# A change to a kernel

A Trainium2 kernel in raw Bass. Each change is traced through the code before it is run; then its result is given, and at the end why.

## The inputs

From the reference program:

~~~python
kernel_name = 'mk_xattn_ffn_d4_seqx_r8_5d6018'
~~~

The reference program's inputs, by name, type and shape:

~~~text
x: float32 [2, 512, 128]
ctx_768: float32 [2, 77, 96]
mask_BxS_bf1: bool [2, 512]
mask_BxS2_bf1: bool [2, 77]
mask_BxS2_bk0: bool [2, 77]
L0_xattn_Wq: float32 [128, 128]
L0_xattn_Wk: float32 [96, 128]
L0_xattn_Wv: float32 [96, 128]
L0_xattn_W_film_in: float32 [128, 256]
L0_xattn_b_film_in: float32 [256]
L0_xattn_W_film_out: float32 [128, 256]
L0_xattn_b_film_out: float32 [256]
L0_xattn_g_norm_in: float32 [128]
L0_xattn_b_norm_in: float32 [128]
L0_xattn_g_norm_out: float32 [128]
L0_xattn_b_norm_out: float32 [128]
L0_xattn_g_ffn: float32 [128]
L0_xattn_b_ffn: float32 [128]
L0_xattn_W1: float32 [128, 512]
L0_xattn_b1: float32 [512]
L0_xattn_W2: float32 [512, 128]
L0_xattn_b2: float32 [128]
L0_xattn_log_dt: float32 [128]
L0_xattn_A_re: float32 [128, 64]
L0_xattn_A_im: float32 [128, 64]
L0_xattn_C_re: float32 [128, 64]
L0_xattn_C_im: float32 [128, 64]
L0_xattn_D_skip: float32 [128]
L0_xattn_mod_gate: float32 []
L0_ffn_Wq: float32 [128, 1024]
L0_ffn_bq: float32 [1024]
L0_ffn_Wk: float32 [128, 1024]
L0_ffn_bk: float32 [1024]
L0_ffn_Wv: float32 [128, 1024]
L0_ffn_bv: float32 [1024]
L0_ffn_Wr: float32 [128, 16]
L0_ffn_br: float32 [16]
L0_ffn_Wo: float32 [256, 128]
L0_ffn_bo: float32 [128]
L1_xattn_Wq: float32 [128, 128]
L1_xattn_Wk: float32 [128, 96]
L1_xattn_Wv: float32 [128, 96]
L1_xattn_Wo: float32 [128, 128]
L1_ffn_signatures_raw: float32 [64, 128]
L1_ffn_knot_values: float32 [8]
L1_ffn_temperature: float32 [1]
L1_ffn_compress_w1: float32 [128, 32]
L1_ffn_compress_b1: float32 [32]
L1_ffn_compress_w2: float32 [32, 2]
L1_ffn_compress_b2: float32 [2]
L1_ffn_spline_w1: float32 [64, 2, 16]
L1_ffn_spline_b1: float32 [64, 16]
L1_ffn_spline_w2: float32 [64, 16, 1]
L1_ffn_spline_b2: float32 [64, 1]
L1_ffn_directions: float32 [64, 128]
L1_ffn_norm_gamma: float32 [128]
L1_ffn_norm_beta: float32 [128]
L1_ffn_output_scale: float32 [1]
L2_xattn_ln_x_g: float32 [96]
L2_xattn_ln_x_b: float32 [96]
L2_xattn_ln_l_g: float32 [128]
L2_xattn_ln_l_b: float32 [128]
L2_xattn_qn_g: float32 [64]
L2_xattn_kn_g: float32 [64]
L2_xattn_Wq: float32 [128, 128]
L2_xattn_Wkv: float32 [256, 96]
L2_xattn_Wlkv: float32 [256, 128]
L2_xattn_Wo: float32 [128, 128]
L2_xattn_bo: float32 [128]
L2_ffn_router_w: float32 [8, 128]
L2_ffn_expert_bias: float32 [8]
L2_ffn_w1: float32 [8, 256, 128]
L2_ffn_w3: float32 [8, 256, 128]
L2_ffn_w2: float32 [8, 128, 256]
L2_ffn_sw1: float32 [2, 256, 128]
L2_ffn_sw3: float32 [2, 256, 128]
L2_ffn_sw2: float32 [2, 128, 256]
L3_xattn_Wq: float32 [128, 1024]
L3_xattn_Wk: float32 [96, 1024]
L3_xattn_Wv: float32 [96, 1024]
L3_xattn_Wo: float32 [1024, 128]
L3_xattn_bo: float32 [128]
L3_ffn_W_fc: float32 [512, 128]
L3_ffn_ln_w: float32 [512]
L3_ffn_ln_b: float32 [512]
L3_ffn_W_proj: float32 [128, 512]
~~~

## The kernel

This version passes the check below. Parts that the changes do not touch are left out, as marked.

~~~python
import numpy as np
import concourse.bass as bass
from concourse import mybir
from contextlib import ExitStack
F32 = mybir.dt.float32
U32 = mybir.dt.uint32
I32 = mybir.dt.int32
U8 = mybir.dt.uint8
ALU = mybir.AluOpType
ACT = mybir.ActivationFunctionType
AX = mybir.AxisListType
P = 128
NB, S, D = 2, 512, 128
NT = NB * S // P
TB = S // P
NC, DC = 77, 96
# ... lines 17 to 19 left out
LA, LB = 32, 16
# ... lines 21 to 31 left out
MAGIC = 1.5 * 2.0 ** 23
NEVER = -3.0e38
MASKED = 1.0e30
PACKS = {
# ... lines 36 to 40 left out
    "cols": [("g_ffn", 1), ("b_ffn", 1), ("b1", HID0 // P), ("wf", 4), ("alt", 1), ("quarter", 1), ("sgn", 1),
             ("off2", 1), ("cb1", 1), ("lnl_g", 1), ("lnl_b", 1), ("qn", 1), ("kn", 1), ("ln3w", 4), ("ln3b", 4),
             ("bq2", HF), ("bk2", HF), ("eps", 1), ("half", 4 * NT), ("br_col", 1), ("euler", 1), ("logdt", 1),
             ("qturn", 1), ("oturn", 1)],
    "small0": [("wr", HF), ("wo0", 2 * D)],
    "s4": [("are", D), ("aim", D), ("cre", D), ("cim", D)],
    "dft": [("cos", 4 * S), ("sin", 4 * S)],
    "ffn0": [("w1", HID0), ("w2", HID0)],
    "head0": [("wqkv", HF * 4 * DF)],
    "l1": [("wq1", D), ("wk1", DC), ("wv1", DC), ("wo1T", D), ("sigT", NTL), ("cw1", CMP), ("cw2", 2), ("tab", TABW)],
    "l2": [("ctxr", NB * DC), ("wq2T", D), ("wlkvT", 2 * D), ("wkvT", 2 * D), ("wo2T", H2 * D), ("router", NE)],
    "moe": [("moe", (NE + NSH) * 3 * HE)],
    "l3": [("wqT3", H3 * D3), ("wk3", H3 * D3), ("wv3", H3 * D3), ("wo3", 8 * D)],
# ... lines 54 to 60 stand in the diff
def program(nc, A, out):
    ctx = ExitStack()
    with ctx:
        def sb(name, *shape, dt=F32):
            return ctx.enter_context(nc.sbuf_tensor(name, list(shape), dt))
        def sem(name):
            return ctx.enter_context(nc.semaphore(name))
        bank = [ctx.enter_context(nc.psum_tensor(f"bank{i}", [P, 512], F32)) for i in range(8)]
        arenaA, arenaB = sb("arenaA", P, 12288), sb("arenaB", P, 14592)
        def part(region, at, *shape):
            n = int(np.prod(shape))
            v = region[:, at:at + n]
            if len(shape) == 1:
                return v
            names = "abcd"[:len(shape)]
            return v.rearrange(f"p ({' '.join(names)}) -> p {' '.join(names)}", **dict(zip(names, shape)))
        packed, loaded, V = {}, {}, {}
# ... lines 78 to 95 left out
        xn = sb("xn", P, NT, D)
        xnT = sb("xnT", P, TOK)
        tmp = sb("tmp", P, NT, D)
        tmp2 = sb("tmp2", P, NT, D)
# ... lines 100 to 107 left out
        ident, quarter = V["ident"], V["quarter"]
# ... lines 109 to 117 left out
        kern_act = sem("kern_act")
# ... lines 119 to 125 left out
        s4_act = sem("s4_act")
        s4_pool = sem("s4_pool")
        w3_vec = sem("w3_vec")
# ... lines 129 to 131 left out
            def link(self, ins):
                self.n += 1
                ins.then_inc(self.s, 1)
                self.eng.wait_ge(self.s, self.n)
# ... lines 136 to 139 left out
        def bm(row, n):
            return row.unsqueeze(1).broadcast_to([row.shape[0], n, row.shape[1]])
# ... lines 142 to 156 left out
        def vec_normalise(dve, i, src, dst):
            for b, r in enumerate(halves()):
                dve.wait_ge(ln_rstd, NB * i + b + 1)
                for t in range(r.start, r.stop):
                    nc.vector.tensor_scalar(dst[:, t, :], src[:, t, :], mv[:, t, 0:1], rstd[:, t:t + 1],
                                            ALU.subtract, ALU.mult).then_inc(ln_done, 1)
# ... lines 163 to 168 left out
        def act_turned(act, n, scale=None, bias=None):
# ... lines 170 to 191 left out
        film = part(arenaA, 0, NT, 4, D)
        xk = part(arenaA, 8192, TB, 3, D)
        yc = part(arenaA, 4096, 4, 2, NB * D)
        kf = part(arenaA, 6144, 4, 2, D)
        pr = part(arenaA, 7168, 4, NB * D)
        kny = sb("kny", 1, D)
# ... lines 198 to 204 stand in the diff
        am_ready, am_turned, amT_ready, film_mm, film_ready = sem("am_ready"), sem("am_turned"), sem("amT_ready"), sem("film_mm"), sem("film_ready")
        x2_ready = sem("x2_ready")
# ... lines 207 to 235 stand in the diff
            for k in ("moe", "l3"):
                sp.dma_start(packed[k], A[k]).then_inc(loaded[k][0], 16)
        def pe_ctx0(pe):
            pe.wait_ge(*loaded["ctx"])
# ... lines 240 to 242 left out
            pe.wait_ge(s4_vec, 2)
# ... lines 244 to 249 left out
        def act_ctx0(act):
            act.wait_ge(ctx0_mm, 1)
            nc.scalar.copy(kT0[:], bank[2][:, 0:NB * NC]).then_inc(ctx0_copy, 1)
            act.wait_ge(ctx0_mm, 2)
            nc.scalar.copy(vT0[:], bank[3][:, 0:NB * NC]).then_inc(ctx0_copy, 1)
            for h in range(H0):
                act.wait_ge(ctx0_mm, 3 + h)
                nc.scalar.copy(f0[:, :, h, :], bank[4 + h][:, 0:NB * NC].rearrange("p (b k) -> p b k", b=NB)).then_inc(ctx0_copy, 1)
            for b in range(NB):
                act.wait_ge(ctx0_mm, 3 + H0 + b)
                nc.scalar.copy(vfilm[0:NC, b, :], bank[2 + b][0:NC, :]).then_inc(ctx0_copy, 1)
        def pe_scores0(pe):
            for t in range(NT):
# ... lines 263 to 266 left out
                if t >= 4:
                    pe.wait_ge(s0_copy, t - 3)
                nc.tensor.matmul(bank[2 + t % 4][:, 0:H0 * NC], xnT[:, t * P:(t + 1) * P],
                                 f0[:, t // TB].rearrange("p h k -> p (h k)"), start=True, stop=True).then_inc(s0_mm, 1)
        def vec_scores0(dve, st):
            dve.wait_ge(masks_ready, 1)
            for t in range(NT):
                dve.wait_ge(s0_mm, t + 1)
                nc.vector.tensor_tensor(s0[:, t], bank[2 + t % 4][:, 0:H0 * NC].rearrange("p (h k) -> p h k", h=H0),
                                        bm(maskb[:, 0, t // TB, :], H0), ALU.add).then_inc(s0_copy, 1)
            dve.wait_ge(s0_copy, NT)
            for t in range(NT):
                for k in range(KEEP // 8):
                    for h in range(H0):
                        src = s0[:, t, h, :] if k == 0 else r0[:, t, h, :]
                        ins = nc.vector.max(top0[:, t, h, 8 * k:8 * k + 8], src)
                    st.link(ins)
                    for h in range(H0):
                        src = s0[:, t, h, :] if k == 0 else r0[:, t, h, :]
                        ins = nc.vector.match_replace(r0[:, t, h, :], top0[:, t, h, 8 * k:8 * k + 8], src, NEVER)
                    if k == KEEP // 8 - 1:
                        ins.then_inc(top_ready, 1)
                    else:
                        st.link(ins)
        def pool_shift0(pool):
            for t in range(NT):
                pool.wait_ge(top_ready, t + 1)
                nc.gpsimd.tensor_tensor(e0[:, t], s0[:, t], bc(top0[:, t, :, 0], P, H0, NC), ALU.subtract).then_inc(shifted0, 1)
        def act_exp0(act):
            for t in range(NT):
                act.wait_ge(shifted0, t + 1)
                nc.scalar.activation(e0[:, t], e0[:, t], ACT.Exp, scale=float(1.0 / np.sqrt(np.float32(DH0)))).then_inc(exp0, 1)
# ... lines 299 to 312 left out
        def pe_film(pe):
# ... lines 314 to 318 left out
            pe.wait_ge(bias_rows, 16 * (NB + 1))
            for t in range(NT):
                if t % TB == 0:
                    pe.wait_ge(amT_ready, t // TB + 1)
                if t >= 4:
                    pe.wait_ge(film_ready, t - 3)
                nc.tensor.matmul(bank[2 + t % 4][:], amT[:, t * P:(t + 1) * P], vfilm[:, t // TB, :],
                                 start=True, stop=True).then_inc(film_mm, 1)
        def act_film(act, st):
            act.wait_ge(ones_set, 1)
            for b in range(NB):
                act.wait_ge(am_turned, b + 1)
                nc.scalar.copy(amT[0:NC, b * S:(b + 1) * S], bank[b][0:NC, :]).then_inc(amT_ready, 1)
            for t in range(NT):
                act.wait_ge(film_mm, t + 1)
                src = bank[2 + t % 4][:].rearrange("p (f s d) -> p f s d", f=2, s=2)
                dst = film[:, t].rearrange("p (f s) d -> p f s d", f=2)
                nc.scalar.activation(dst[:, :, 0], src[:, :, 0], ACT.Identity, scale=V["gate"], bias=1.0)
                nc.scalar.activation(dst[:, :, 1], src[:, :, 1], ACT.Copy, scale=V["gate"]).then_inc(film_ready, 1)
        def pool_masks(pool, st):
# ... lines 339 to 342 left out
            st.link(nc.gpsimd.tensor_scalar(maskb[:], maskb[:], 1.0, MASKED, ALU.subtract, ALU.mult))
            nc.gpsimd.tensor_scalar(tmask[:], tmask[:], 1.0 / H0, None, ALU.mult).then_inc(masks_ready, 1)
        dtc, dtd = sb("dtc", P, 1), q[6]
        def pool_dt(pool):
            pool.wait_ge(*loaded["cols"])
            nc.gpsimd.tensor_tensor(dtc[:], V["euler"], V["logdt"], ALU.pow).then_inc(s4_pool, 1)
        def vec_dt(dve):
            dve.wait_ge(s4_pool, 1)
            dve.wait_ge(*loaded["ctx"])
            nc.vector.tensor_scalar(dtd, ident, dtc[:], float(P), ALU.mult, ALU.mult).then_inc(s4_vec, 1)
        def pe_dt(pe):
# ... lines 354 to 370 stand in the diff
            L(tt(aim[:], dtb[:], V["aim"], ALU.mult))
            L(ts(ang[:], aim[:], float(1.0 / (2.0 * np.pi)), None, ALU.mult))
            L(ts(q[1][:], ang[:], MAGIC, MAGIC, ALU.add, ALU.subtract))
# ... lines 374 to 384 stand in the diff
            L(tt(b, V["aim"], V["aim"], ALU.mult))
            L(tt(a, a, b, ALU.add))
            L(Vv.reciprocal(inv, a))
            dve.wait_ge(s4_act, 3)
            L(ts(a, em1, -1.0, 1.0, ALU.mult, ALU.add))
            L(Vv.reciprocal(b, a))
            L(stt(em1, em1, 2.0, b, ALU.mult, ALU.mult))
            L(stt(a, s1, 2.0, s1, ALU.mult, ALU.mult))
            L(tt(b, em1, a, ALU.mult))
            L(tt(b, em1, b, ALU.subtract))
            L(tt(b, b, a, ALU.subtract))
# ... lines 396 to 409 left out
            L(tt(d, V["cim"], a, ALU.mult))
            L(tt(b, b, d, ALU.add))
            L(ts(be[:], b, -2.0, None, ALU.mult))
            dve.wait_ge(s4_act, 6)
            L(tt(gg4[:], gg4[:], bc(al[:], P, D, LB), ALU.mult))
            dve.wait_ge(s4_act, 7)
            L(tt(sG, sG, bc(be[:], P, D, LB), ALU.mult))
            L(tt(gg4[:], gg4[:], sG, ALU.add))
            dve.wait_ge(s4_act, 8)
            tt(gg4[:], gg4[:], eG, ALU.mult).then_inc(s4_vec, 1)
        def pool_s4(pool):
# ... lines 421 to 426 stand in the diff
        def act_s4(act):
            A_ = nc.scalar.activation
            act.wait_ge(s4_vec, 3)
            A_(q[0][:], are[:], ACT.Tanh, scale=0.5).then_inc(s4_act, 1)
            act.wait_ge(s4_vec, 4)
            A_(q[1][:], ang[:], ACT.Sin, scale=0.5 * TURN).then_inc(s4_act, 1)
            A_(q[2][:], ang[:], ACT.Sin, scale=TURN).then_inc(s4_act, 1)
            act.wait_ge(s4_vec, 5)
# ... lines 435 to 440 stand in the diff
            A_(sG, rGs, ACT.Sin, scale=-TURN, bias=V["oturn"]).then_inc(s4_act, 1)
            act.wait_ge(s4_pool, 3)
            A_(eG, eG, ACT.Exp).then_inc(s4_act, 1)
# ... lines 444 to 546 stand in the diff
            for b in range(NB):
                pe.wait_ge(ln_T, NB * 1 + b + 1)
                for c in range(4):
                    if n >= 4:
                        pe.wait_ge(ff_gelu, n - 3)
                    nc.tensor.matmul(bank[2 + n % 4][:], V["w1"][:, c * P:(c + 1) * P], xnT[:, b * S:(b + 1) * S],
                                     start=True, stop=True).then_inc(ff_mm, 1)
                    n += 1
            for b in range(NB):
                pe.wait_ge(ff_gelu, 4 * b + 4)
                for q4 in range(TB):
# ... lines 558 to 608 left out
        def pe_route(pe):
            for b in range(NB):
                pe.wait_ge(ln_T, NB * 2 + b + 1)
                nc.tensor.matmul(bank[2 + b][0:HF, :], wr, xnT[:, b * S:(b + 1) * S], start=True, stop=True).then_inc(route_pe, 1)
            pe.wait_ge(route_vec, 1)
            nc.tensor.transpose(bank[4][0:NB, 0:HF], dist[:], ident[0:HF, 0:HF]).then_inc(route_pe, 1)
        def vec_route(dve, st):
# ... lines 616 to 620 left out
            Vv.tensor_scalar(dist[:], dist[:], 1.0 / S, V["br_col"][0:HF], ALU.mult, ALU.add).then_inc(route_vec, 1)
            dve.wait_ge(route_pe, 3)
            st.link(Vv.tensor_reduce(gmax[:], bank[4][0:NB, 0:HF], AX.X, ALU.max))
            Vv.tensor_scalar(dt2[:], bank[4][0:NB, 0:HF], gmax[:], None, ALU.subtract).then_inc(route_vec, 1)
# ... lines 625 to 636 left out
            dve.wait_ge(*loaded["head0"])
# ... lines 638 to 648 left out
        def pe_qkv0(pe):
            n = 0
            for b in range(NB):
                pe.wait_ge(heads_ready, b + 1)
                for pair in range(2):
                    for w in range(2):
                        if n >= 4:
                            pe.wait_ge(qk_ready, n - 3)
                        nc.tensor.matmul(bank[2 + n % 4][:], wsel[:, b, w, 2 * pair:2 * pair + 2, :].rearrange("p j c -> p (j c)"),
                                         xnT[:, b * S:(b + 1) * S], start=True, stop=True).then_inc(qk_mm, 1)
# ... lines 659 to 811 left out
        def act_fold1(act):
            act.wait_ge(fold1_mm, 1)
            nc.scalar.copy(a1[:], bank[2][0:DC, 0:D]).then_inc(fold1_copy, 1)
            act.wait_ge(fold1_mm, 2)
            nc.scalar.copy(bm1[:], bank[3][0:DC, 0:D]).then_inc(fold1_copy, 1)
            act.wait_ge(fold1_mm, 3)
            nc.scalar.copy(m1[:], bank[2][:, 0:NB * NC]).then_inc(fold1_copy, 1)
            act.wait_ge(fold1_mm, 4)
            nc.scalar.copy(vw1[:], bank[3][0:NC, 0:NB * D].rearrange("p (b d) -> p b d", b=NB)).then_inc(fold1_copy, 1)
# ... lines 821 to 962 left out
        def act_l1f(act):
            for b in range(NB):
                act.wait_ge(l1f_pe, b + 3)
                nc.scalar.activation(hT1[:, b * S:(b + 1) * S], bank[4 + b][0:CMP, :], ACT.Gelu, bias=V["cb1"][0:CMP]).then_inc(l1f_act, 1)
            act.wait_ge(l1f_vec, 1)
            nc.scalar.activation(sc1[:], sc1[:], ACT.Exp, scale=-1.0).then_inc(l1f_act, 1)
# ... lines 969 to 972 left out
            for b in range(NB):
                act.wait_ge(l1f_pe, b + 6)
                nc.scalar.copy(ohT[:, b * S:(b + 1) * S], bank[b][0:NTL, :]).then_inc(l1f_act, 1)
            for m in range(NT // 2):
                act.wait_ge(l1f_pe, m + 8)
                nc.scalar.copy(got[:, 2 * m:2 * m + 2, :], bank[2 + m][:, 0:2 * TABW].rearrange("p (k n) -> p k n", k=2)).then_inc(l1f_act, 1)
# ... lines 979 to 998 left out
        def vec_l1f(dve, st):
# ... lines 1000 to 1006 left out
            Vv.tensor_tensor(comp[:], bank[6][:, 0:2 * NT].rearrange("p (t c) -> p t c", c=2), bm(V["cb2"], NT), ALU.add).then_inc(l1f_vec, 1)
# ... lines 1008 to 1086 left out
        c2_mm, c2_copy = sem("c2_mm"), sem("c2_copy")
# ... lines 1088 to 1092 left out
        def vec_c2_moments(dve, st):
            dve.wait_ge(*loaded["l2"])
# ... lines 1095 to 1105 left out
        def vec_c2_norm(dve, st):
            cr = V["ctxr"][0:NC].rearrange("p (b d) -> p b d", b=NB)
            dve.wait_ge(c2_powers, 1)
            for b in range(NB):
                ins = nc.vector.tensor_scalar(cn2[:, b, :], cr[:, b, :], mvc[:, b, 0:1], rdc[:, b:b + 1], ALU.subtract, ALU.mult)
            st.link(ins)
# ... lines 1112 to 1118 stand in the diff
            ins.then_inc(c2_mm, 1)
            pe.wait_ge(c2_copy, 1)
            for b in range(NB):
                ins = nc.tensor.matmul(bank[7][0:NC, b * 2 * D:(b + 1) * 2 * D], cnT2[:, b * NC:(b + 1) * NC], V["wkvT"][0:DC], start=True, stop=True)
            ins.then_inc(c2_mm, 1)
        def act_c2(act):
            act.wait_ge(c2_mm, 1)
            nc.scalar.copy(cnT2[:], bank[6][0:DC, 0:NB * NC]).then_inc(c2_copy, 1)
            act.wait_ge(c2_mm, 2)
            nc.scalar.copy(kvc[:], bank[7][0:NC, :].rearrange("p (b n) -> p b n", b=NB)).then_inc(c2_copy, 1)
        def vec_c2_squares(dve, st):
            dve.wait_ge(c2_copy, 2)
# ... lines 1131 to 1148 left out
        def act_c2_keys(act):
            act.wait_ge(c2_mm, 3)
            nc.scalar.activation(kcT[:], bank[6][:, 0:NB * NC].rearrange("p (b k) -> p b k", b=NB), ACT.Copy, scale=V["kn"]).then_inc(c2_copy, 1)
        def vec_latents(dve):
            dve.wait_ge(twice_ready, 2)
            for t in range(NT):
                nc.vector.tensor_scalar(tmp2[:, t, :], xn[:, t, :], mv2[:, t:t + 1], None, ALU.mult).then_inc(lat_done, 1)
# ... lines 1156 to 1162 left out
                nc.tensor.matmul(bank[2 + t % 4][:, 0:3 * D], xnT[:, t * P:(t + 1) * P], packed["l2"][:, at:at + 3 * D],
                                 start=True, stop=True).then_inc(qkv2_mm, 1)
# ... lines 1165 to 1170 left out
        def act_qkv2(act):
            for t in range(NT):
                act.wait_ge(qkv2_mm, t + 1)
                nc.scalar.copy(qkv2[:, t, :], bank[2 + t % 4][:, 0:3 * D]).then_inc(qkv2_copy, 1)
            for w, (dst, g) in enumerate(((qT2, V["qn"]), (kT2, V["kn"]))):
                for b in range(NB):
                    act.wait_ge(qk2_turned, 2 * w + b + 1)
                    nc.scalar.activation(dst[:, b * S:(b + 1) * S], bank[2 * w + b][:], ACT.Copy, scale=g).then_inc(qkT2_ready, 1)
# ... lines 1179 to 1203 left out
        def pe_attend2(pe):
            pe.wait_ge(c2_copy, 3)
# ... lines 1206 to 1214 left out
            for n in range(NU2 + 5):
                if n < NU2:
# ... lines 1217 to 1220 left out
                    nc.tensor.matmul(bank[n % 3][:], qT2[r, t * P:(t + 1) * P], kT2[r, b * S:(b + 1) * S], start=True, stop=True).then_inc(a2_mm, 1)
                m = n - 2
                if 0 <= m < NU2:
# ... lines 1224 to 1230 left out
                    nc.tensor.transpose(bank[3][0:NC, 0:P], pb2[:, m % 3, KL:KL + NC], ident).then_inc(a2_turned, 1)
# ... lines 1232 to 1283 left out
        def act_attend2(act):
            for n in range(NU2 + 4):
                if n < NU2:
# ... lines 1287 to 1292 left out
                    nc.scalar.activation(pb2[:, n % 3, KL:KL + NC], sc2[t // TB][:, ctx_unit(n) % (TB * H2), :], ACT.Exp, bias=nm2[:, n:n + 1],
                                         scale=D2 ** -0.5, accum_out=rsb[:, t, h:h + 1]).then_inc(a2_exp, 1)
                m = n - 2
                if 0 <= m < NU2:
# ... lines 1297 to 1299 left out
                    nc.scalar.copy(pT2[0:NC, m % 3, TB * P:(TB + 1) * P], bank[3][0:NC, 0:P]).then_inc(p2_act, 1)
                if n >= 4 and n % 2 == 0 and (n - 4) // 2 < NT:
# ... lines 1302 to 1305 left out
                    nc.scalar.copy(oT2[:, t % 2], bank[6 + t % 2][0:D2, 0:2 * P]).then_inc(oT2_ready, 1)
# ... lines 1307 to 1315 left out
        def pe_moe(pe):
# ... lines 1317 to 1321 left out
            pe.wait_ge(*loaded["moe"])
            for n in range(4 * NX + 2):
                if n < 4 * NX:
# ... lines 1325 to 1328 left out
                    nc.tensor.matmul(bank[n % 2][:], w[:, c * P:(c + 1) * P], xnT[:, b * S:(b + 1) * S], start=True, stop=True).then_inc(up_mm, 1)
# ... lines 1330 to 1350 left out
        def vec_moe(dve, st):
# ... lines 1352 to 1357 left out
            Vv.tensor_tensor(e2x[:], m8[:, :, 1], m8[:, :, 0], ALU.subtract).then_inc(lg_diff, 1)
# ... lines 1359 to 1370 left out
            for n in range(4 * NX + 4):
# ... lines 1372 to 1378 left out
                if n >= 4 and n % 2 == 0:
# ... lines 1380 to 1384 left out
                    if e < NE:
                        for q4 in range(TB):
                            t = b * TB + q4
                            ins = Vv.scalar_tensor_tensor(X[:, t, :], bank[4 + m % 3][:, q4 * P:(q4 + 1) * P], cw[:, t, e:e + 1], X[:, t, :],
                                                          ALU.mult, ALU.add)
                    else:
                        ins = Vv.tensor_tensor(X[:, b * TB:(b + 1) * TB, :], bank[4 + m % 3][:].rearrange("p (q d) -> p q d", d=D),
                                               X[:, b * TB:(b + 1) * TB, :], ALU.add)
# ... lines 1393 to 1399 stand in the diff
        pT3 = part(arenaB, 2464, 2, CK3, P)
        mx3, sm3 = sb("mx3", P, 2, H3), sb("sm3", P, 2, H3)
        kv3_mm, kv3_copy, f3_mm, f3_copy, vw3_out, vw3_in = sem("kv3_mm"), sem("kv3_copy"), sem("f3_mm"), sem("f3_copy"), [sem("vw3_out_even"), sem("vw3_out_odd")], sem("vw3_in")
        s3_mm, s3_shift, s3_exp, s3_norm, s3_turned, pT3_ready, y3_mm, x3_added = (
            sem(n) for n in ("s3_mm", "s3_shift", "s3_exp", "s3_norm", "s3_turned", "pT3_ready", "y3_mm", "x3_added"))
        def pe_fold3(pe, first, last):
            for c in range(first, last):
# ... lines 1407 to 1414 left out
                for i in range(2):
                    r = slice(D3 * i, D3 * (i + 1))
                    nc.tensor.matmul(bank[4 + i][:, 0:NB * NC], V["wqT3"][r, cc], k3[r, c % 2, :], start=True, stop=True).then_inc(f3_mm, 1)
# ... lines 1418 to 1421 left out
        def act_fold3(act, first, last):
            for c in range(first, last):
                act.wait_ge(kv3_mm, 2 * c + 1)
                nc.scalar.copy(k3[:, c % 2, :], bank[2][:, 0:NB * NC]).then_inc(kv3_copy, 1)
                act.wait_ge(kv3_mm, 2 * c + 2)
                nc.scalar.copy(v3[:, c % 2, :], bank[3][:, 0:NB * NC]).then_inc(kv3_copy, 1)
                for i in range(2):
                    act.wait_ge(f3_mm, 4 * c + 2 * i + 1)
                    nc.scalar.activation(f3[:, :, 2 * c + i, :], bank[4 + i][:, 0:NB * NC].rearrange("p (b k) -> p b k", b=NB), ACT.Copy,
                                         scale=D3 ** -0.5).then_inc(f3_copy, 1)
# ... lines 1432 to 1434 left out
                    nc.scalar.copy(vws[0:NC, c % 2, i], bank[6 + i][0:NC, 0:NB * D].rearrange("p (b d) -> p b d", b=NB)).then_inc(f3_copy, 1)
        def sync_fold3(sp):
            for c in range(H3 // 2):
                sp.wait_ge(f3_copy, 4 * c + 4)
                for i in range(2):
                    h = 2 * c + i
                    for b in range(NB):
                        sp.dma_start(A["vw_scratch"][b, h * NC:(h + 1) * NC, :], vws[0:NC, c % 2, i, b]).then_inc(vw3_out[c % 2], 16)
            for c in range(2):
                sp.wait_ge(vw3_out[c], 16 * H3)
            full = HK3 // P
            for b in range(NB):
                sp.dma_start(vw3[:, b, 0:full, :], A["vw_scratch"][b, 0:full * P, :].rearrange("(c p) d -> p c d", p=P)).then_inc(vw3_in, 16)
                sp.dma_start(vw3[0:HK3 - full * P, b, full, :], A["vw_scratch"][b, full * P:HK3, :]).then_inc(vw3_in, 16)
# ... lines 1449 to 1481 left out
        def act_attend3(act):
            for n in range(NT + 1):
# ... lines 1484 to 1487 left out
                if 0 <= t < NT:
                    for g in range(3):
# ... lines 1490 to 1492 left out
                        if g < 2:
                            nc.scalar.copy(pT3[:, t % 2, 4 * g:4 * g + 4, :], bank[3 + g][:].rearrange("p (c q) -> p c q", q=P)).then_inc(pT3_ready, 1)
                        else:
                            nc.scalar.copy(pT3[:, t % 2, 8, :], bank[5][:, 0:P])
                            nc.scalar.copy(pT3[0:LASTW, t % 2, 9, :], bank[5][0:LASTW, P:2 * P]).then_inc(pT3_ready, 1)
        def vec_attend3(dve, st):
            Vv = nc.vector
            for n in range(NT + 3):
                if n < NT:
                    if n >= 2:
                        dve.wait_ge(s3_turned, 3 * (n - 1))
                    for i, (h0, h1) in enumerate(HB3):
# ... lines 1505 to 1507 left out
                        Vv.tensor_tensor(p3[:, n % 2, h0:h1, :], s, bc(mx3[:, n % 2, h0:h1], P, h1 - h0, NC), ALU.subtract).then_inc(s3_shift, 1)
# ... lines 1509 to 1513 left out
                if 0 <= t < NT:
# ... lines 1515 to 1517 left out
                    Vv.tensor_tensor(X[:, t, :], bank[6 + t % 2][:, 0:P], tmp[:, t, :], ALU.add).then_inc(x3_added, 1)
# ... lines 1519 to 1525 left out
        wsum_mm, tern_ready = sem("wsum_mm"), sem("tern_ready")
        h3_mm, g3_ready, mv3_ready, rd3_ready, g3_norm, g3_turned, g3T_dve, g3T_act, y4_mm, x4_added = (
            sem(n) for n in ("h3_mm", "g3_ready", "mv3_ready", "rd3_ready", "g3_norm", "g3_turned", "g3T_dve", "g3T_act", "y4_mm", "x4_added"))
        def vec_weights3(dve):
            dve.wait_ge(*loaded["l3f"])
            for i in range(2):
                ins = nc.vector.tensor_reduce(wsum[:, i:i + 1], tern[i], AX.X, ALU.add, apply_absolute_value=True)
            ins.then_inc(w3_vec, 1)
        def pe_weights3(pe):
            pe.wait_ge(w3_vec, 1)
            nc.tensor.matmul(bank[7][:, 0:2], V["avg"], wsum[:], start=True, stop=True).then_inc(wsum_mm, 1)
        def vec_gamma3(dve, st):
            dve.wait_ge(wsum_mm, 1)
            st.link(nc.vector.tensor_scalar(wgam[:], bank[7][:, 0:2], 1.0 / HID3, 1e-6, ALU.mult, ALU.add))
            nc.vector.reciprocal(wgam[:], wgam[:]).then_inc(w3_vec, 1)
        def pool_ternary3(pool, st):
            G = nc.gpsimd
            pool.wait_ge(w3_vec, 2)
            pool.wait_ge(kern_pe, 4)
            for i in range(2):
                st.link(G.tensor_scalar(ternb, tern[i], wgam[:, i:i + 1], -0.5, ALU.mult, ALU.is_lt))
                st.link(G.tensor_scalar(tern[i], tern[i], wgam[:, i:i + 1], 0.5, ALU.mult, ALU.is_gt))
                ins = G.tensor_tensor(tern[i], tern[i], ternb, ALU.subtract)
# ... lines 1549 to 1579 left out
        def act_l3f(act):
            for n in range(NT + 3):
# ... lines 1582 to 1587 left out
                if 0 <= t < NT:
# ... lines 1589 to 1591 left out
                    for c in range(2):
                        ins = nc.scalar.activation(g3T[:, t % 3, c * P:(c + 1) * P], bank[4 + 2 * (t % 2)][:, c * P:(c + 1) * P], ACT.Identity,
                                                   scale=V["ln3w"][:, c:c + 1], bias=V["ln3b"][:, c:c + 1])
# ... lines 1595 to 1600 left out
        def vec_l3f(dve, st):
            Vv = nc.vector
            for n in range(NT + 4):
# ... lines 1604 to 1608 left out
                if 0 <= t < NT:
# ... lines 1610 to 1612 left out
                    Vv.tensor_scalar(g3n[:, t % 3, :], g3[:, t % 3, :], mv3[:, t, 0:1], rd3[:, t:t + 1], ALU.subtract, ALU.mult).then_inc(g3_norm, 1)
# ... lines 1614 to 1628 left out
        def _(sp):
            sync_loads(sp)
            if LAST_STAGE >= 7:
                sync_fold3(sp)
            sp.wait_ge(final_stage_done, 1)
            sp.dma_start(out.rearrange("b (q p) d -> p (b q) d", p=P), X[:]).then_inc(stored, 16)
            sp.wait_ge(stored, 16)
        @block.tensor
        def _(pe):
            pe_dt(pe)
            pe_ctx0(pe)
# ... lines 1640 to 1651 stand in the diff
                pe_turn(pe, ln_done, NT * 3, xn)
                pe_route(pe)
                pe_qkv0(pe)
                pe_attend0(pe)
            if LAST_STAGE >= 3:
                pe_turn(pe, ln_done, NT * 4, xn)
                pe_l1x(pe)
            if LAST_STAGE >= 4:
                pe_turn(pe, ln_done, NT * 5, xn)
# ... lines 1661 to 1665 left out
            if LAST_STAGE >= 6:
                pe_turn(pe, ln_done, NT * 8, xn)
                pe_moe(pe)
            if LAST_STAGE >= 7:
                pe_turn(pe, ln_done, NT * 9, xn)
                pe_attend3(pe)
            if LAST_STAGE >= 8:
                pe_turn(pe, ln_done, NT * 10, xn)
                pe_l3f(pe)
        @block.scalar
        def _(act):
# ... lines 1677 to 1689 stand in the diff
            if LAST_STAGE >= 2:
                act_turned(act, 2)
                act_route(act)
                act_qk0(act)
# ... lines 1694 to 1713 left out
        @block.gpsimd
        def _(pool):
            st = Steps(pool, pool_step)
            pool_dt(pool)
# ... lines 1718 to 1727 stand in the diff
            if LAST_STAGE >= 2:
                pool_rstd(pool, st, 3)
                pool_bias(pool, 3, V["bo0"], bias_added)
            if LAST_STAGE >= 3:
# ... lines 1732 to 1746 left out
                pool_bias(pool, 9, V["bo3"], bias_added)
            if LAST_STAGE >= 8:
                pool_rstd(pool, st, 10)
                pool_l3f(pool, st)
# ... lines 1751 to 1776 stand in the diff
            vec_normalise(dve, 1, xt, tmp2)
            vec_ffn0(dve, st)
            vec_moments(dve, st, 2, xt)
            vec_normalise(dve, 2, xt, tmp2)
            dve.wait_ge(ln_done, NT * 3)
            vec_affine_add(dve, st, tmp2, V["g_out"], V["b_out"])
            if LAST_STAGE >= 2:
                vec_moments(dve, st, 3, X)
                vec_normalise(dve, 3, X, xn)
# ... lines 1786 to 1825 left out
def _packed(I):
# ... lines 1827 to 1832 left out
    def chunks(a):
        return a.reshape(-1, P, a.shape[1]).transpose(1, 0, 2).reshape(P, -1)
    ang = 2.0 * np.pi * (np.outer(np.arange(S), np.arange(S)) % (2 * S)) / (2 * S)
    row, col = {}, {}
    it = {
# ... lines 1838 to 1863 left out
        "are": np.tile(I["L0_xattn_A_re"].T, (2, 1)), "aim": np.tile(I["L0_xattn_A_im"].T, (2, 1)),
# ... lines 1865 to 1896 left out
def kernel(**inputs):
# ... lines 1898 to 1901 left out
    A = {}
    for name, a in arrays.items():
        A[name] = nc.dram_tensor(f"in_{name}_dram", a.shape, mybir.dt.from_np(a.dtype), kind="ExternalInput").ap()
    A["vw_scratch"] = nc.dram_tensor("vw_scratch", (NB, HK3, D), F32, kind="Internal").ap()
# ... lines 1906 to 1909 left out
~~~

## The check

Each version is built for the chip and then run in the instruction-level simulator with its race detector on. The run must end, and the outputs must be finite and agree with the reference within bounds. A version can fail by a data race, a semaphore race, a deadlock, NaN or inf, wrong values, a read of memory that it has not written, or a refusal by the build. The simulator fills memory that was never written with NaN and refuses most reads of bytes that still belong to an earlier tile.

## Change 1, to the kernel above

~~~diff
--- before.py
+++ after.py
@@ -54,7 +54,7 @@
     "l3f": [("wfcT", HID3), ("wpT", HID3)],
 }
 WIDTH = {k: sum(n for _, n in v) for k, v in PACKS.items()}
-LOADS = [("ctx", "rows", "cols"), ("s4",), ("dft",), ("ffn0", "small0", "l1", "l2", "l3f"), ("head0",), ("moe", "l3")]
+LOADS = [("cols", "ctx"), ("rows",), ("l2", "l3f", "l1"), ("s4",), ("dft",), ("ffn0", "small0"), ("head0",), ("moe", "l3")]
 LAST_STAGE = 8
 SPLITK = 3
 FOLD_EARLY = 4
@@ -198,7 +198,7 @@
         yny = sb("yny", 1, NB, D)
         xt = sb("xt", P, NT, D)
         hT0 = part(arenaA, 8192, 4, TOK)
-        altrow = arenaA[0:1, 11264:11264 + S]
+        altrow = arenaA[0:1, 11776:11776 + S]
         masks_ready, ctx0_mm, ctx0_copy, bias_rows = sem("masks_ready"), sem("ctx0_mm"), sem("ctx0_copy"), sem("bias_rows")
         ones_set = sem("ones_set")
         s0_mm, s0_copy, top_ready, shifted0, exp0 = sem("s0_mm"), sem("s0_copy"), sem("top_ready"), sem("shifted0"), sem("exp0")
@@ -207,29 +207,26 @@
         dft_mm, kf_ready, spec_used, prod_ready, y_mm, xt_ready = (sem("dft_mm"), sem("kf_ready"), sem("spec_used"),
                                                                     sem("prod_ready"), sem("y_mm"), sem("xt_ready"))
         ff_mm, ff_gelu, ff_out, b2_added = sem("ff_mm"), sem("ff_gelu"), sem("ff_out"), sem("b2_added")
-        ang, are, aim, dtb, al, be = (tmp[:, i, :] for i in range(6))
+        dtb = sb("dtb", P, D)
+        ang, are, aim, al, be = (tmp[:, i, :] for i in range(5))
         q = [xt[:, i, :] for i in range(8)]
-        big = [arenaA[:, i * D * LA:(i + 1) * D * LA] for i in range(3)]
         hh4 = part(arenaB, 8416, D, LA)
         gg4 = part(arenaB, 12512, D, LB)
-        ka = part(arenaA, 8192, D, LB)[0:LA]
-        kTl = part(arenaA, 10240, S)
+        ka = part(arenaB, 0, D, LB)[0:LA]
+        kTl = part(arenaB, 2048, S)
         s4_vec, s4_pe = sem("s4_vec"), sem("s4_pe")
         def sync_loads(sp):
+            for k in ("cols", "ctx"):
+                sp.dma_start(packed[k][:], A[k]).then_inc(loaded[k][0], 16)
             sp.dma_start(X[:], A["x"].rearrange("(t p) d -> p t d", p=P)).then_inc(x_loaded, 16)
-            for k in ("ctx", "rows", "cols"):
-                if k == "rows":
-                    sp.dma_start(packed[k][:], A[k].rearrange("a n -> (a n)").partition_broadcast(P)).then_inc(loaded[k][0], 16)
-                else:
-                    sp.dma_start(packed[k][:], A[k]).then_inc(loaded[k][0], 16)
             sp.dma_start(masks8[:], A["masks"].partition_broadcast(P)).then_inc(masks_loaded, 16)
             sp.dma_start(tmask8[:], A["tmask"]).then_inc(masks_loaded, 16)
+            sp.dma_start(packed["rows"][:], A["rows"].rearrange("a n -> (a n)").partition_broadcast(P)).then_inc(loaded["rows"][0], 16)
             for b in range(NB):
                 sp.dma_start(vfilm[NC:NC + 1, b, :], A["bfilm"]).then_inc(bias_rows, 16)
-            for k in ("s4", "dft", "ffn0", "small0", "l1", "l2", "l3f"):
+            sp.dma_start(altrow, A["altrow"]).then_inc(bias_rows, 16)
+            for k in ("l2", "l3f", "l1", "s4", "dft", "ffn0", "small0"):
                 sp.dma_start(packed[k][:], A[k]).then_inc(loaded[k][0], 16)
-            sp.wait_ge(s4_pool, 4)
-            sp.dma_start(altrow, A["altrow"]).then_inc(bias_rows, 16)
             sp.wait_ge(y_mm, TB)
             sp.dma_start(packed["head0"], A["head0"]).then_inc(loaded["head0"][0], 16)
             sp.wait_ge(ff_out, NB)
@@ -354,17 +351,18 @@
             pe.wait_ge(s4_vec, 1)
             nc.tensor.matmul(bank[7][:, 0:D], V["avg"], dtd, start=True, stop=True).then_inc(s4_pe, 1)
         steps = V["iotaa"].unsqueeze(1).broadcast_to([P, D, LA])
-        uH, rH, eH = (x.rearrange("p (d l) -> p d l", d=D) for x in big)
-        uG, rGc = part(arenaA, 0, D, LB), part(arenaA, D * LB, D, LB)
-        rGs, eG, sG = (part(arenaB, i * D * LB, D, LB) for i in range(3))
-        def vec_s4(dve, st):
+        uH, rH, eH = part(arenaB, 0, D, LA), part(arenaB, D * LA, D, LA), part(arenaA, 4096, D, LA)
+        uG, rGc, eG, sG = (part(arenaB, i * D * LB, D, LB) for i in range(4))
+        rGs = part(arenaA, 9728, D, LB)
+        def vec_dt_row(dve):
+            dve.wait_ge(s4_pe, 1)
+            nc.vector.tensor_copy(dtb[:], bank[7][:, 0:D]).then_inc(s4_vec, 1)
+        def vec_phase(st, r, u, off):
+            st.link(nc.vector.tensor_scalar(r, u, off, MAGIC, ALU.add, ALU.add))
+            return nc.vector.scalar_tensor_tensor(r, r, MAGIC, u, ALU.subtract, ALU.subtract)
+        def vec_s4_rows(dve, st):
             Vv, L = nc.vector, st.link
             tt, ts, stt = Vv.tensor_tensor, Vv.tensor_scalar, Vv.scalar_tensor_tensor
-            def phase(r, u, off):
-                L(ts(r, u, off, MAGIC, ALU.add, ALU.add))
-                return stt(r, r, MAGIC, u, ALU.subtract, ALU.subtract)
-            dve.wait_ge(s4_pe, 1)
-            Vv.tensor_copy(dtb[:], bank[7][:, 0:D]).then_inc(s4_vec, 1)
             dve.wait_ge(s4_vec, 2)
             dve.wait_ge(*loaded["s4"])
             tt(are[:], dtb[:], V["are"], ALU.mult).then_inc(s4_vec, 1)
@@ -374,11 +372,14 @@
             tt(ang[:], ang[:], q[1][:], ALU.subtract).then_inc(s4_vec, 1)
             dve.wait_ge(s4_vec, 4)
             L(stt(uH, bc(ang[:], P, D, LA), float(LB), steps, ALU.mult, ALU.mult))
-            phase(rH, uH, V["quarter"]).then_inc(s4_vec, 1)
+            vec_phase(st, rH, uH, V["quarter"]).then_inc(s4_vec, 1)
+        def vec_s4_cols(dve, st):
+            Vv, L = nc.vector, st.link
+            tt, ts, stt = Vv.tensor_tensor, Vv.tensor_scalar, Vv.scalar_tensor_tensor
             dve.wait_ge(s4_vec, 5)
             L(tt(uG, bc(ang[:], P, D, LB), steps[:, :, 0:LB], ALU.mult))
-            phase(rGc, uG, V["quarter"]).then_inc(s4_vec, 1)
-            phase(rGs, uG, V["off2"]).then_inc(s4_vec, 1)
+            vec_phase(st, rGc, uG, V["quarter"]).then_inc(s4_vec, 1)
+            vec_phase(st, rGs, uG, V["off2"]).then_inc(s4_vec, 1)
             em1, s1, s2, inv = q[0][:], q[1][:], q[2][:], q[4][:]
             a, b, c, d = q[3][:], q[5][:], q[6][:], q[7][:]
             L(tt(a, V["are"], V["are"], ALU.mult))
@@ -421,6 +422,7 @@
             G = nc.gpsimd
             pool.wait_ge(s4_vec, 3)
             G.tensor_tensor(eH, bc(are[:], P, D, LA), steps, ALU.mult).then_inc(s4_pool, 1)
+            pool.wait_ge(s4_act, 4)
             G.tensor_tensor(eG, bc(are[:], P, D, LB), steps[:, :, 0:LB], ALU.mult).then_inc(s4_pool, 1)
             pool.wait_ge(s4_act, 5)
             G.tensor_tensor(hh4[:], hh4[:], eH, ALU.mult).then_inc(s4_pool, 1)
@@ -435,6 +437,8 @@
             A_(hh4[:], rH, ACT.Sin, scale=-TURN, bias=V["qturn"]).then_inc(s4_act, 1)
             act.wait_ge(s4_pool, 2)
             A_(eH, eH, ACT.Exp, scale=float(LB)).then_inc(s4_act, 1)
+            act_c2_keys(act)
+            act.wait_ge(s4_act, 4)
             act.wait_ge(s4_vec, 6)
             A_(gg4[:], rGc, ACT.Sin, scale=-TURN, bias=V["qturn"]).then_inc(s4_act, 1)
             act.wait_ge(s4_vec, 7)
@@ -444,103 +448,113 @@
         def pe_kernel(pe):
             pe.wait_ge(s4_vec, 8)
             pe.wait_ge(s4_pool, 4)
-            pe.wait_ge(s0_copy, NT)
+            pe.wait_ge(film_ready, NT)
+            pe.wait_ge(c2_copy, 3)
+            pe.wait_ge(w3_vec, 2)
             per = 512 // LB
             for d in range(D):
-                ins = nc.tensor.matmul(bank[2 + d // per][0:LA, (d % per) * LB:(d % per + 1) * LB],
+                ins = nc.tensor.matmul(bank[4 + d // per][0:LA, (d % per) * LB:(d % per + 1) * LB],
                                        hh4[:, d, :], gg4[:, d, :], start=True, stop=True)
                 if d % per == per - 1:
                     ins.then_inc(kern_pe, 1)
             pe.wait_ge(kern_act, 4)
             for b in range(LB):
-                ins = nc.tensor.transpose(bank[6][:, b * LA:(b + 1) * LA], ka[:, :, b], ident[0:LA, 0:LA])
+                ins = nc.tensor.transpose(bank[4][:, b * LA:(b + 1) * LA], ka[:, :, b], ident[0:LA, 0:LA])
             ins.then_inc(kern_pe, 1)
             pe.wait_ge(kern_act, 5)
             for j in range(TB):
-                ins = nc.tensor.transpose(bank[7][:, j * P:(j + 1) * P], kTl[:, j * P:(j + 1) * P], ident)
+                ins = nc.tensor.transpose(bank[5][:, j * P:(j + 1) * P], kTl[:, j * P:(j + 1) * P], ident)
             ins.then_inc(kern_pe, 1)
         def act_kernel(act):
             per = 512 // LB
             for i in range(4):
                 act.wait_ge(kern_pe, i + 1)
-                nc.scalar.copy(ka[:, i * per:(i + 1) * per, :], bank[2 + i][0:LA, :].rearrange("p (d b) -> p d b", b=LB)).then_inc(kern_act, 1)
+                nc.scalar.copy(ka[:, i * per:(i + 1) * per, :], bank[4 + i][0:LA, :].rearrange("p (d b) -> p d b", b=LB)).then_inc(kern_act, 1)
             act.wait_ge(kern_pe, 5)
-            nc.scalar.copy(kTl[:].rearrange("p (a b) -> p a b", b=LB), bank[6][:].rearrange("p (b a) -> p a b", b=LB)).then_inc(kern_act, 1)
+            nc.scalar.copy(kTl[:].rearrange("p (a b) -> p a b", b=LB), bank[4][:].rearrange("p (b a) -> p a b", b=LB)).then_inc(kern_act, 1)
             act.wait_ge(kern_pe, 6)
-            nc.scalar.copy(xk[:, :, 2, :], bank[7][:].rearrange("p (j d) -> p j d", d=D)).then_inc(kern_act, 1)
+            nc.scalar.copy(xk[:, :, 2, :], bank[5][:].rearrange("p (j d) -> p j d", d=D)).then_inc(kern_act, 1)
+        def vec_affine_in(dve, st):
+            dve.wait_ge(*loaded["rows"])
+            st.link(nc.vector.tensor_tensor(tmp2[:], tmp2[:], bm(V["g_in"], NT), ALU.mult))
+            nc.vector.tensor_tensor(tmp2[:], tmp2[:], bm(V["b_in"], NT), ALU.add).then_inc(x2_ready, 1)
         def vec_film(dve, st):
-            st.link(nc.vector.tensor_tensor(tmp[:], tmp2[:], bm(V["g_in"], NT), ALU.mult))
-            st.link(nc.vector.tensor_tensor(tmp[:], tmp[:], bm(V["b_in"], NT), ALU.add))
+            dve.wait_ge(x2_ready, 1)
             dve.wait_ge(film_ready, NT)
-            st.link(nc.vector.tensor_tensor(tmp[:], tmp[:], film[:, :, 0, :], ALU.mult))
-            for b in range(NB):
-                ins = nc.vector.tensor_tensor(xk[:, :, b, :], tmp[:, b * TB:(b + 1) * TB, :],
+            st.link(nc.vector.tensor_tensor(tmp2[:], tmp2[:], film[:, :, 0, :], ALU.mult))
+            for b in range(NB):
+                ins = nc.vector.tensor_tensor(xk[:, :, b, :], tmp2[:, b * TB:(b + 1) * TB, :],
                                               film[:, b * TB:(b + 1) * TB, 1, :], ALU.add)
             ins.then_inc(x2_ready, 1)
-        def pe_dft(pe):
+        def pe_dft_x(pe):
             pe.wait_ge(*loaded["dft"])
-            pe.wait_ge(c2_copy, 3)
-            pe.wait_ge(w3_vec, 2)
-            pe.wait_ge(kern_act, 6)
-            pe.wait_ge(x2_ready, 1)
+            pe.wait_ge(x2_ready, 2)
             for j in range(4):
                 for c, m in enumerate(("cos", "sin")):
                     for q4 in range(TB):
-                        ins = nc.tensor.matmul(bank[2 * j + c][:, 0:3 * D], V[m][:, q4 * S + j * P:q4 * S + (j + 1) * P],
-                                               xk[:, q4].rearrange("p b d -> p (b d)"), start=(q4 == 0), stop=(q4 == TB - 1))
+                        ins = nc.tensor.matmul(bank[j][:, c * NB * D:(c + 1) * NB * D], V[m][:, q4 * S + j * P:q4 * S + (j + 1) * P],
+                                               xk[:, q4, 0:NB].rearrange("p b d -> p (b d)"), start=(q4 == 0), stop=(q4 == TB - 1))
                 ins.then_inc(dft_mm, 1)
-            pe.wait_ge(spec_used, 1)
+        KBANK = (6, 7, 4, 6)
+        def pe_dft_k(pe):
+            pe.wait_ge(kern_act, 6)
+            for j in range(4):
+                if j == 3:
+                    pe.wait_ge(kf_ready, 1)
+                for c, m in enumerate(("cos", "sin")):
+                    for q4 in range(TB):
+                        ins = nc.tensor.matmul(bank[KBANK[j]][:, c * D:(c + 1) * D], V[m][:, q4 * S + j * P:q4 * S + (j + 1) * P],
+                                               xk[:, q4, 2], start=(q4 == 0), stop=(q4 == TB - 1))
+                ins.then_inc(dft_mm, 1)
             for q4 in range(TB):
-                ins = nc.tensor.matmul(bank[0][0:1, 0:3 * D], V["alt"], xk[:, q4].rearrange("p b d -> p (b d)"),
+                ins = nc.tensor.matmul(bank[5][0:1, 0:3 * D], V["alt"], xk[:, q4].rearrange("p b d -> p (b d)"),
                                        start=(q4 == 0), stop=(q4 == TB - 1))
             ins.then_inc(dft_mm, 1)
+        def pe_dft_back(pe):
             pe.wait_ge(prod_ready, 5)
             for i in range(TB):
                 for j in range(4):
                     for c, m in enumerate(("cos", "sin")):
-                        nc.tensor.matmul(bank[2 + i][:, 0:NB * D], V[m][:, j * S + i * P:j * S + (i + 1) * P],
+                        nc.tensor.matmul(bank[4 + i][:, 0:NB * D], V[m][:, j * S + i * P:j * S + (i + 1) * P],
                                          yc[:, j, c], start=(j == 0 and c == 0), stop=False)
-                nc.tensor.matmul(bank[2 + i][:, 0:NB * D], altrow[0:1, i * P:(i + 1) * P],
+                nc.tensor.matmul(bank[4 + i][:, 0:NB * D], altrow[0:1, i * P:(i + 1) * P],
                                  yny[0:1].rearrange("p b d -> p (b d)"), start=False, stop=True).then_inc(y_mm, 1)
         def act_dft(act):
             for j in range(4):
-                act.wait_ge(dft_mm, j + 1)
-                for c in range(2):
-                    ins = nc.scalar.activation(kf[:, j, c, :], bank[2 * j + c][:, 2 * D:3 * D], ACT.Copy, scale=V["wf"][:, j:j + 1])
-                ins.then_inc(kf_ready, 1)
-            act.wait_ge(dft_mm, 5)
-            nc.scalar.activation(kny[:], bank[0][0:1, 2 * D:3 * D], ACT.Copy, scale=1.0 / (2 * S)).then_inc(kf_ready, 1)
+                act.wait_ge(dft_mm, 4 + j + 1)
+                nc.scalar.activation(kf[:, j].rearrange("p c d -> p (c d)"), bank[KBANK[j]][:, 0:2 * D], ACT.Copy,
+                                     scale=V["wf"][:, j:j + 1]).then_inc(kf_ready, 1)
+            act.wait_ge(dft_mm, 9)
+            nc.scalar.activation(kny[:], bank[5][0:1, 2 * D:3 * D], ACT.Copy, scale=1.0 / (2 * S)).then_inc(kf_ready, 1)
         def vec_spectrum(dve, st):
             tt = nc.vector.tensor_tensor
+            for b in range(NB):
+                tt(tmp[:, b * TB:(b + 1) * TB, :], xk[:, :, b, :], bm(V["dskip"], TB), ALU.mult)
             for j in range(4):
                 dve.wait_ge(kf_ready, j + 1)
-                xc, xs = (bank[2 * j + c][:, 0:NB * D].rearrange("p (b d) -> p b d", b=NB) for c in range(2))
-                kc, ks = (bm(kf[:, j, c, :], NB) for c in range(2))
-                p = [pr[:, i, :].rearrange("p (b d) -> p b d", b=NB) for i in range(4)]
                 if j:
                     dve.wait_ge(prod_ready, j)
-                tt(p[0], xc, kc, ALU.mult)
-                tt(p[1], xs, ks, ALU.mult)
-                tt(p[2], xs, kc, ALU.mult)
-                tt(p[3], xc, ks, ALU.mult).then_inc(spec_used, 1)
+                x = bank[j][:].rearrange("p (n d) -> p n d", d=D)
+                p = pr[:].rearrange("p i (b d) -> p (i b) d", d=D)
+                tt(p[:, 0:2 * NB], x, bm(kf[:, j, 0, :], 2 * NB), ALU.mult)
+                tt(p[:, 2 * NB:4 * NB], x, bm(kf[:, j, 1, :], 2 * NB), ALU.mult).then_inc(spec_used, 1)
                 dve.wait_ge(spec_used, j + 1)
-                tt(yc[:, j, 0], pr[:, 0], pr[:, 1], ALU.subtract)
-                tt(yc[:, j, 1], pr[:, 2], pr[:, 3], ALU.add).then_inc(prod_ready, 1)
+                tt(yc[:, j, 0], pr[:, 0], pr[:, 3], ALU.subtract)
+                tt(yc[:, j, 1], pr[:, 1], pr[:, 2], ALU.add).then_inc(prod_ready, 1)
             dve.wait_ge(kf_ready, 5)
-            tt(yny[:], bank[0][0:1, 0:NB * D].rearrange("p (b d) -> p b d", b=NB), bm(kny[:], NB), ALU.mult).then_inc(prod_ready, 1)
+            tt(yny[:], bank[5][0:1, 0:NB * D].rearrange("p (b d) -> p b d", b=NB), bm(kny[:], NB), ALU.mult).then_inc(prod_ready, 1)
         def vec_xt(dve, st):
             tt = nc.vector.tensor_tensor
-            for b in range(NB):
-                ins = tt(tmp[:, b * TB:(b + 1) * TB, :], xk[:, :, b, :], bm(V["dskip"], TB), ALU.mult)
-            st.link(ins)
-            tv = tmp[:].rearrange("p (b q) d -> p q b d", b=NB)
+            chunks = lambda v: v.rearrange("p (b q) d -> p q b d", b=NB)
+            tv, xv, xnv = chunks(tmp[:]), chunks(xt[:]), chunks(xn[:])
+            f2, f3_ = chunks(film[:, :, 2, :]), chunks(film[:, :, 3, :])
             for i in range(TB):
                 dve.wait_ge(y_mm, i + 1)
-                ins = tt(tv[:, i], bank[2 + i][:, 0:NB * D].rearrange("p (b d) -> p b d", b=NB), tv[:, i], ALU.add)
+                st.link(tt(tv[:, i], bank[4 + i][:, 0:NB * D].rearrange("p (b d) -> p b d", b=NB), tv[:, i], ALU.add))
+                st.link(tt(tv[:, i], tv[:, i], f2[:, i], ALU.mult))
+                st.link(tt(tv[:, i], tv[:, i], f3_[:, i], ALU.add))
+                ins = tt(xv[:, i], tv[:, i], xnv[:, i], ALU.add)
             st.link(ins)
-            st.link(tt(tmp[:], tmp[:], film[:, :, 2, :], ALU.mult))
-            st.link(tt(tmp[:], tmp[:], film[:, :, 3, :], ALU.add))
-            st.link(tt(xt[:], tmp[:], xn[:], ALU.add))
         def pe_ffn0(pe):
             pe.wait_ge(*loaded["ffn0"])
             n = 0
@@ -1112,7 +1126,6 @@
             st.link(nc.vector.tensor_tensor(cn2[:], cn2[:], bm(V["lnx_g"][0:NC], NB), ALU.mult))
             nc.vector.tensor_tensor(cn2[:], cn2[:], bm(V["lnx_b"][0:NC], NB), ALU.add).then_inc(c2_scaled, 1)
         def pe_c2(pe):
-            pe.wait_ge(kern_act, 6)
             pe.wait_ge(c2_scaled, 1)
             for b in range(NB):
                 ins = nc.tensor.transpose(bank[6][0:DC, b * NC:(b + 1) * NC], cn2[:, b, :], ident[0:NC, 0:NC])
@@ -1393,7 +1406,7 @@
                     ins.then_inc(moe_added, 1)
         f3 = part(arenaB, 9400, NB, H3, NC)
         vw3 = part(arenaB, 11864, NB, CK3, D)
-        k3, v3 = sb("k3", P, 2, NB * NC), sb("v3", P, 2, NB * NC)
+        k3, v3 = part(packed["dft"], 1024, 2, NB * NC), part(packed["dft"], 1024 + 2 * NB * NC, 2, NB * NC)
         vws = part(packed["dft"], 0, 2, 2, NB, D)
         HB3 = [(0, 6), (6, 11), (11, 16)]
         p3 = part(arenaB, 0, 2, H3, NC)
@@ -1640,12 +1653,14 @@
             pe_turn(pe, ln_done, NT * 0, xn)
             pe_scores0(pe)
             pe_fold1(pe)
-            pe_kernel(pe)
             pe_c2(pe)
+            pe_weights3(pe)
             pe_film(pe)
             pe_c2_keys(pe)
-            pe_weights3(pe)
-            pe_dft(pe)
+            pe_dft_x(pe)
+            pe_kernel(pe)
+            pe_dft_k(pe)
+            pe_dft_back(pe)
             pe_turn(pe, ln_done, NT * 1, tmp2)
             pe_ffn0(pe)
             if LAST_STAGE >= 2:
@@ -1677,13 +1692,12 @@
             st = Steps(act, act_step)
             act_ctx0(act)
             act_turned(act, 0)
+            act_fold1(act)
+            act_c2(act)
+            act_exp0(act)
+            act_film(act, st)
             act_s4(act)
-            act_fold1(act)
             act_kernel(act)
-            act_exp0(act)
-            act_c2(act)
-            act_film(act, st)
-            act_c2_keys(act)
             act_dft(act)
             act_turned(act, 1, V["g_ffn"], V["b_ffn"])
             act_ffn0(act)
@@ -1718,10 +1732,10 @@
             pool_rstd(pool, st, 0)
             pool_rstd_twice(pool, st, 0, twice_ready)
             pool_masks(pool, st)
-            pool_s4(pool)
             pool_c2_rstd(pool, st)
             pool_shift0(pool)
             pool_c2_inv(pool, st)
+            pool_s4(pool)
             pool_ternary3(pool, st)
             pool_rstd(pool, st, 1)
             pool_rstd(pool, st, 2)
@@ -1751,26 +1765,29 @@
         @block.vector
         def _(dve):
             st = Steps(dve, dve_step)
+            vec_dt(dve)
             dve.wait_ge(x_loaded, 16)
-            vec_dt(dve)
             vec_moments(dve, st, 0, X)
+            vec_dt_row(dve)
             vec_normalise(dve, 0, X, xn)
             dve.wait_ge(twice_ready, 1)
             dve.wait_ge(ln_done, NT)
             for t in range(NT):
                 ins = nc.vector.tensor_scalar(tmp2[:, t, :], xn[:, t, :], mv2[:, t:t + 1], None, ALU.mult)
             st.link(ins)
-            vec_s4(dve, st)
+            vec_affine_in(dve, st)
             vec_c2_moments(dve, st)
-            vec_scores0(dve, st)
+            vec_weights3(dve)
             vec_sigs(dve, st)
             vec_c2_norm(dve, st)
-            vec_weights3(dve)
+            vec_scores0(dve, st)
             vec_probs0(dve, st)
             vec_c2_squares(dve, st)
-            vec_film(dve, st)
+            vec_s4_rows(dve, st)
             vec_c2_scale(dve)
             vec_gamma3(dve, st)
+            vec_film(dve, st)
+            vec_s4_cols(dve, st)
             vec_spectrum(dve, st)
             vec_xt(dve, st)
             vec_moments(dve, st, 1, xt)
~~~

### Trace

**Step 1. Hunks in order.**
- LOADS: regrouped load semaphores.
- `altrow`: moves to arenaA 11776.
- `dtb`: own tensor. `ang, are, aim, al, be`: tmp rows 0 to 4. `ka`, `kTl`: arenaB 0 and 2048.
- `sync_loads`: new DMA order; altrow is loaded early, without the `s4_pool` wait.
- S4: `uH`, `rH` in arenaB 0 to 8192; `eH` in arenaA 4096 to 8192; `rGs` in arenaA 9728; `uG, rGc, eG, sG` in arenaB. `vec_s4` is split into `vec_dt_row`, `vec_s4_rows`, `vec_s4_cols`.
- `pool_s4`: new wait on `s4_act` 4. `act_s4`: `act_c2_keys` and a wait are put inside.
- Kernel and DFT: banks 4 to 7 for the kernel, 0 to 3 for x, KBANK (6, 7, 4, 6) for k; film works in tmp2; `x2_ready` counts to 2.
- `pe_c2`: loses `pe.wait_ge(kern_act, 6)`.
- `k3`, `v3`: into `packed["dft"]`.
- Tensor queue: `pe_c2`, `pe_weights3`, `pe_film`, `pe_c2_keys`, `pe_dft_x`, and so on. Scalar, gpsimd and vector queues are reordered too.

**Step 2. `s4_vec` and its partners.** Do the counts still match? Vector increments are dtd 1, dtb 2, are 3, ang 4, rH 5, rGc 6, rGs 7, gg4 8, in queue order. `s4_pool`: dtc 1, eH 2, eG 3, hh4 4. `s4_act`: 1 to 3 for Tanh and two Sin, hh4 4, eH 5, gg4 6, sG 7, eG 8. The Pool wait for `s4_act` 4 precedes eG, and 4 needs only `s4_vec` 5, from `vec_s4_rows`. No cycle arises here.

**Step 3. S4 overlays.** eG (arenaB 4096 to 6144) and sG (6144 to 8192) cover rH. hh4's Sin is the last reader of rH and gives `s4_act` 4; Pool waits for 4 before eG, and Scalar waits for it before sG. uG and rGc cover uH, whose last reader is the rH phase, closed by `dve.wait_ge(s4_vec, 5)`. ka and kTl cover uG and rGc; `pe_kernel` waits `s4_vec` 8, after `s4_act` 6. kf, yc and pr cover eH (4096 to 8192); `pe.wait_ge(s4_pool, 4)` precedes the kernel matmuls and so `dft_mm` 5. What else lived in arenaB 0 to 8192 is in lines left out, so rH against attention buffers cannot be settled.

**Step 4. altrow.** It occupies 11776 to 12288, beyond rGs (9728 to 11776) and xk (8192 to 9728). `pe_film` waits `bias_rows` 16 * 3 = 48, counting two vfilm rows and altrow. The read in `pe_dft_back` comes later on the same queue. This closes.

**Step 5. Dropped `kern_act` wait in `pe_c2`.** That wait guarded banks 6 and 7 from the kernel's use. The kernel now runs after `pe_c2_keys`, and `pe_kernel` carries `pe.wait_ge(c2_copy, 3)`, so the kernel side is covered. The other neighbour of `pe_c2` on the tensor queue is new: `pe_weights3`.

**Step 6. `pe_c2` followed by `pe_weights3`.** `pe_c2` ends with matmuls for b = 0, 1 into `bank[7][0:NC, b * 2 * D:(b + 1) * 2 * D]`, columns 0 to 511, and increments `c2_mm` to 2. Scalar then runs `act.wait_ge(c2_mm, 2)` and `nc.scalar.copy(kvc[:], bank[7][0:NC, :]...)`, giving `c2_copy` 2.

The next tensor instructions are `pe.wait_ge(w3_vec, 1)` and `nc.tensor.matmul(bank[7][:, 0:2], V["avg"], wsum[:], start=True, stop=True)`. This is bank 7, columns 0 and 1, all partitions. Does the wait order it after the kvc copy? `w3_vec` reaches 1 in `vec_weights3`, which the Vector queue now runs right after `vec_c2_moments` and before `vec_c2_norm`. `pe_c2` itself waits `c2_scaled` 1, from the end of `vec_c2_norm`. So `w3_vec` is already 1 when `pe_c2` starts, and the wait is passed at once.

Before the change `pe_film` and `pe_c2_keys` stood between them. Keys are derived from kvc after `c2_copy` 2 in `vec_c2_squares`, and the chain through `vec_c2_scale` to `pe_c2_keys` put the gamma matmul after the copy. The new order removes that chain. The only `c2_copy` wait before `pe_weights3` is `pe.wait_ge(c2_copy, 1)`, which covers cnT2 alone.

The two-column matmul therefore follows the kv matmuls directly, while the Scalar copy is only released by `c2_mm` 2. The write and the read of bank 7, partitions 0 to 76, columns 0 and 1, have no order. The Trainium skill's PSUM page states that a TensorE write and a ScalarE read in one bank and quadrant at once raise `PSUM_COLLISION`, with no hardware stall. In addition kv columns 0 and 1 of batch 0 can be overwritten before the copy takes them.

**Step 7. Could another order hide it?** PE completes matmuls in program order, but the Scalar copy is on another queue and nothing makes PE wait for it. `vec_gamma3` reads bank 7 only after `wsum_mm` and does not protect the copy. All the lines of `pe_c2` from its first wait, `act_c2` and `pe_weights3` are printed, so no hidden wait can intervene there.

**Step 8. DFT banks.** `pe_dft_x` uses banks 0 to 3 after `x2_ready` 2, which needs all of `film_ready`. `pe_dft_k`'s j = 2 reuses bank 4 after `kern_act` 6, and j = 3 reuses bank 6 after `kf_ready` 1. The Nyquist row in bank 5 follows `kern_act` 6. `pe_dft_back` waits `prod_ready` 5, so every reader of banks 4 to 7 is done. These hold.

**Step 9. Liveness.** Scalar runs `act_film` before `act_s4`; film needs `vec_probs0`, which precedes `vec_s4_rows`. `act_c2_keys` needs `c2_mm` 3 from `pe_c2_keys`, fed by `vec_c2_scale`, which stands after `vec_s4_rows` and before `vec_film`. `pe_ctx0` waits `s4_vec` 2, given after `vec_moments` 0. No printed cycle appears; `vec_sigs` is left out.

**Step 10. k3 and v3.** vws takes dft columns 0 to 1023; k3 and v3 take 1024 to 1639 of 4096. Fold matmuls issue after `pe_dft_back` on PE. Whether another pack shares those columns is in lines left out.

**Step 11. Weighing.** The unordered pair on bank 7 in step 6 exists on every run and is met early, before the DFT. Wrong kv values would be its consequence, but the detector is expected to name the pair first. The forecast is a data race between the `pe_weights3` matmul and the `act_c2` copy.

Verdict before the run: it fails with a data race (chance of passing: 4 in 100).

### Result

The version failed with a data race.

~~~text
PsumBankConflict: PSUM bank conflict (core 0): Activation READ(bank7) and the earlier PE WRITE(bank7) both use PSUM bank 7, partitions 0-31, and nothing orders them: the earlier instruction is PE instruction #35 and engine Activation is only synchronized with PE instructions through #34.
Prior Instruction I-185 :  PE Matmult wait:S[w3_vec]>=1 out=[dt.float32@bank7_set:[[512, 128], [1, 2]]] in=[dt.float32@wsum_set:[[2, 128], [1, 2]], dt.float32@in_ctx_set+1178:[[1306, 128], [1, 128]]] start_tensor_calc=True stop_tensor_calc=True tile_size=(128, 128) tile_position=(0, 0)  update:S[wsum_mm]++1
Current Instruction I-2435 : ACT TensorCopy wait:S[c2_mm]>=2 out=[dt.float32@kvc_set:[[512, 77], [1, 512]]] in=[dt.float32@bank7_set:[[512, 77], [1, 512]]]  update:S[c2_copy]++1
  F
~~~

## Trying a fix

Step 6 found this: PE instruction #35, the `wsum_mm` matmul, and the `kvc` copy waiting `c2_mm` 2 conflict in bank 7; Activation is synchronized only through #34. `pe_weights3` must wait for `c2_copy` 2, which keeps its new queue place.

~~~diff
--- before.py
+++ after.py
@@ -1546,4 +1546,5 @@
             ins.then_inc(w3_vec, 1)
         def pe_weights3(pe):
+            pe.wait_ge(c2_copy, 2)
             pe.wait_ge(w3_vec, 1)
             nc.tensor.matmul(bank[7][:, 0:2], V["avg"], wsum[:], start=True, stop=True).then_inc(wsum_mm, 1)
~~~

The second `c2_copy` increment comes from the `kvc` copy itself, so the matmul can write bank 7 only afterwards. `act_c2` stands before `act_exp0` and needs only `c2_mm` 2, already issued, so no cycle arises. The third increment follows on the same Scalar queue and needs `c2_mm` 3. The remaining risk is a fault hidden behind this one, likely an arena or `packed["dft"]` overlay resting on left-out lines; a pass is still more probable. Chance of passing: 76 in 100.

The patched version passed the check.

The run confirms that `pe.wait_ge(c2_copy, 2)` cures the fault in the simulator, though the patched version was not run on a chip. It adds no more order than needed: the film matmuls in `pe_film`, next on the queue, already wait for `amT_ready`, which Scalar posts behind `act_c2`. Change 1 stays whole. Moving `pe_weights3` back behind `pe_film` would serve too, at the cost of its new place. The feared overlay fault, resting on left-out lines, did not show.

## Why change 1 failed

A wait for a writer's inputs does not by itself order it after the reader of the bank it writes; here `w3_vec` says only that `wsum` is ready. Before the change `pe_film` ran between `pe_c2` and `pe_weights3`. Its wait for `amT_ready`, raised in `act_film`, queued behind `act_c2`, put the copy first.

A run on a chip could go wrong too. By the PSUM page of the Trainium skill, a TensorE write and a ScalarE read in one bank and quadrant at once raise `PSUM_COLLISION`, with no stall, and the reader mostly gets wrong data. Even without an overlap in time, an early gamma matmul overwrites kv columns 0 and 1 of batch 0.

The trace in hindsight. The forecast of a data race was right, and step 6 decided it. Its account of the earlier protection runs through `vec_c2_squares` and `pe_c2_keys`, partly left out; the printed `amT_ready` wait in `pe_film` already gives that order. Step 9's dependence of the film on `vec_probs0` also rests on left-out lines. The pass of the patched version settles, for the simulator, the doubts left in steps 3 and 10 about arenaB and the dft columns, and the liveness in step 9.

To carry over. When a reordering changes what stands between two PE writes to one PSUM bank and quadrant, check that a wait on PE before the second still follows, directly or through a chain, the read that drains the first.
